# A change to a kernel

A Trainium2 kernel in Tile for eight cores. Each change is traced through the code before it is run; then its result is given, and at the end why.

## The inputs

From the reference program:

~~~python
kernel_name = 'mk_conv_preact_d1_conv_nhwc1024_a5e183'
_drawn_inputs = setup_float32
def setup_float32(seed: int = 0):
    np.random.seed(seed)
    _w = jnp.asarray
    def _rec_inputs():
        import jax
        import jax.numpy as jnp
        _gk = jax.random.key(0)
        x = -0.0002928 + 1 * jax.random.normal(jax.random.fold_in(_gk, 1), (2, 16, 128, 1024), jnp.float32)
        return x
    x = _rec_inputs()
    def _L0_conv_setup():
        import jax, jax.numpy as jnp
        import numpy as np
        EMBED_DIM = 1024
        NUM_HEADS = 16
        LB_HEADS = 8
        LA_HEADS = 8
        HEAD_DIM = EMBED_DIM // NUM_HEADS
        def _masked_attention(xf, Wq, Wk, Wv, lookahead):
            q = jnp.einsum('bnd,hed->bhne', xf, Wq)
            k = jnp.einsum('bnd,hed->bhne', xf, Wk)
            v = jnp.einsum('bnd,hed->bhne', xf, Wv)
            scale = 1.0 / jnp.sqrt(jnp.asarray(q.shape[-1], q.dtype))
            s = jnp.einsum('bhqe,bhke->bhqk', q, k) * scale
            n = s.shape[-1]
            i = jnp.arange(n)
            mask = i[:, None] <= i[None, :] if lookahead else i[:, None] >= i[None, :]
            s = jnp.where(mask, s, jnp.finfo(s.dtype).min)
            p = jax.nn.softmax(s, axis=-1)
            return jnp.einsum('bhqk,bhke->bhqe', p, v)
        key = jax.random.key(0)
        ks = jax.random.split(key, 8)
        B, T, F, D = (2, 16, 128, EMBED_DIM)
        def xavier(k, shape):
            fan_out, fan_in = (shape[-2], shape[-1])
            lim = float(np.sqrt(6.0 / (fan_in + fan_out)))
            return jax.random.uniform(k, shape, jnp.float32, -lim, lim)
        return {'x': jax.random.normal(ks[0], (B, T, F, D), jnp.float32), 'Wq_lb': xavier(ks[1], (LB_HEADS, HEAD_DIM, D)), 'Wk_lb': xavier(ks[2], (LB_HEADS, HEAD_DIM, D)), 'Wv_lb': xavier(ks[3], (LB_HEADS, HEAD_DIM, D)), 'Wq_la': xavier(ks[4], (LA_HEADS, HEAD_DIM, D)), 'Wk_la': xavier(ks[5], (LA_HEADS, HEAD_DIM, D)), 'Wv_la': xavier(ks[6], (LA_HEADS, HEAD_DIM, D)), 'Wo': xavier(ks[7], (D, D))}
    _L0_conv_all = _L0_conv_setup()
    _L0_conv_in = {k: v for k, v in _L0_conv_all.items() if k in ('Wq_lb', 'Wk_lb', 'Wv_lb', 'Wq_la', 'Wk_la', 'Wv_la', 'Wo', )}
    del _L0_conv_all
    return {
        "x": x,
        "L0_conv_Wq_lb": _L0_conv_in["Wq_lb"],
        "L0_conv_Wk_lb": _L0_conv_in["Wk_lb"],
        "L0_conv_Wv_lb": _L0_conv_in["Wv_lb"],
        "L0_conv_Wq_la": _L0_conv_in["Wq_la"],
        "L0_conv_Wk_la": _L0_conv_in["Wk_la"],
        "L0_conv_Wv_la": _L0_conv_in["Wv_la"],
        "L0_conv_Wo": _L0_conv_in["Wo"],
    }
def setup_float32(seed=0):
    import zlib
    import numpy as np
    out = dict(_drawn_inputs(seed))
    spreads = {}
    factors = {}
    for name, (base, spread) in spreads.items():
        noise = np.random.default_rng([zlib.crc32(name.encode()), seed]).standard_normal(out[name].shape)
        drawn = base * np.exp(spread * noise) if base else spread * noise
        out[name] = jnp.asarray(drawn.astype(out[name].dtype))
    for name, factor in factors.items():
        out[name] = (out[name] * factor).astype(out[name].dtype)
    return out
def setup_inputs():
    return {k: jnp.asarray(v).astype(jnp.bfloat16) for k, v in setup_float32(0).items()}
~~~

## The kernel

This version passes the check below.

~~~python
from concourse import bass, mybir
from concourse.masks import make_identity
BF = mybir.dt.bfloat16
F32 = mybir.dt.float32
ACT = mybir.ActivationFunctionType
OP = mybir.AluOpType
GROUPS = [list(range(8))]
def input_shard_spec():
    spec = {"x": ("core_a", None, None, None)}
    for w in ("Wq", "Wk", "Wv"):
        for side in ("lb", "la"):
            spec[f"L0_conv_{w}_{side}"] = (("core_b", "hbm"), None, None)
    return spec
def kernel(tc, ins, outs):
    nc = tc.nc
    x = ins["x"]
    out = outs[0]
    xf = x[0].rearrange("t p d -> (t p) d")
    with (
        tc.sbuf_pool(name="const", bufs=1) as const,
        tc.sbuf_pool(name="big", bufs=1) as big,
        tc.sbuf_pool(name="work", bufs=1) as work,
        tc.psum_pool(name="ps", bufs=1) as ps,
    ):
        ident = const.tile([128, 128], BF, name="ident")
        make_identity(nc, ident[:])
        gavg = const.tile([128, 128], F32, name="gavg")
        nc.vector.memset(gavg[:], 0.0)
        for g in range(4):
            nc.vector.memset(gavg[32 * g : 32 * g + 32, 32 * g : 32 * g + 32], 1.0 / 32.0)
        mhalf = const.tile([128, 1], F32, name="mhalf")
        nc.vector.memset(mhalf[:], -0.5)
        wT = {}
        for w, side in (("Wk", "lb"), ("Wq", "lb")):
            wT[w, side] = big.tile([128, 8, 128], BF, name=f"{w}{side}")
            nc.sync.dma_start_transpose(
                out=wT[w, side][:], in_=ins[f"L0_conv_{w}_{side}"].rearrange("h e d -> (h e) d")
            )
        xT = [big.tile([128, 2048], BF, name=f"xT{c}") for c in range(8)]
        for c in range(8):
            nc.sync.dma_start_transpose(out=xT[c][:], in_=xf[:, 128 * c : 128 * c + 128])
        wvT = big.tile([128, 8, 256], BF, name="wvT")
        for s, side in enumerate(("lb", "la")):
            nc.sync.dma_start_transpose(
                out=wvT[:, :, 128 * s : 128 * s + 128],
                in_=ins[f"L0_conv_Wv_{side}"].rearrange("h e d -> (h e) d"),
            )
        for w, side in (("Wk", "la"), ("Wq", "la")):
            wT[w, side] = big.tile([128, 8, 128], BF, name=f"{w}{side}")
            nc.sync.dma_start_transpose(
                out=wT[w, side][:], in_=ins[f"L0_conv_{w}_{side}"].rearrange("h e d -> (h e) d")
            )
        woT = big.tile([128, 8, 1024], BF, name="woT")
        nc.sync.dma_start_transpose(out=woT[:], in_=ins["L0_conv_Wo"][:, :])
        xres = big.tile([128, 2, 2, 1024], BF, name="xres")
        pid = nc.sync.partition_id()
        for t in range(2):
            for hh in range(2):
                src = x[0, bass.ds((pid % 4) * 2 + (8 * t + hh), 1), :, :]
                nc.sync.dma_start(
                    out=xres[64 * hh : 64 * hh + 64, t, :, :],
                    in_=src.rearrange("o (g j) f -> j (o g) f", g=2),
                )
        kT = [big.tile([128, 2048], BF, name=f"kT{t}") for t in range(2)]
        qT = [big.tile([128, 2048], BF, name=f"qT{t}") for t in range(2)]
        sA = [ps.tile([128, 2, 512], F32, name="s", bufs=2) for _ in range(2)]
        oA = [ps.tile([128, 512], F32, name="o", bufs=2) for _ in range(2)]
        gA = ps.tile([128, 512], F32, name="g", bufs=2)
        accs = [sA[0][:, 0, :], sA[0][:, 1, :], sA[1][:, 0, :], sA[1][:, 1, :], oA[0][:], oA[1][:], gA[:]]
        jobs = [("Wk", 0), ("Wq", 0), ("Wk", 1), ("Wq", 1), ("Wk", 2), ("Wq", 2), ("Wk", 3)]
        stat_ps = ps.tile([128, 8, 2], F32, name="g", bufs=2)
        junk = work.tile([128, 1024], BF, name="junk")
        for c in range(8):
            st = work.tile([128, 2, 6], F32, name="st", bufs=3)
            mv = work.tile([128, 2], F32, name="mv", bufs=3)
            sm = work.tile([128, 2], F32, name="sm", bufs=3)
            for i in range(2):
                nc.vector.bn_stats(out=st[:, i, :], in_=xT[c][:, 512 * i : 512 * i + 512])
            nc.scalar.activation(junk[:], xT[c][:, 1024:2048], ACT.Square, accum_out=sm[:, 1:2])
            nc.scalar.activation(junk[:], xT[c][:, 1024:2048], ACT.Identity, accum_out=sm[:, 0:1])
            nc.vector.bn_aggr(out=mv[:], in_=st[:])
            cmb = work.tile([128, 2], F32, name="cmb", bufs=3)
            nc.vector.scalar_tensor_tensor(
                out=mv[:, 1:2], in0=mv[:, 0:1], scalar=mv[:, 0:1], in1=mv[:, 1:2], op0=OP.mult, op1=OP.add
            )
            nc.vector.tensor_scalar(out=mv[:], in0=mv[:], scalar1=0.5, scalar2=None, op0=OP.mult)
            nc.vector.scalar_tensor_tensor(
                out=cmb[:], in0=sm[:], scalar=1.0 / 2048.0, in1=mv[:], op0=OP.mult, op1=OP.add
            )
            nc.tensor.matmul(stat_ps[:, c, :], gavg[:], cmb[:], start=True, stop=True)
            gs = work.tile([128, 4], F32, name="gs", bufs=3)
            nc.vector.tensor_copy(gs[:, 0:2], stat_ps[:, c, :])
            nc.vector.tensor_scalar(
                out=gs[:, 2:3], in0=gs[:, 0:1], scalar1=gs[:, 0:1], scalar2=None, op0=OP.mult
            )
            nc.vector.scalar_tensor_tensor(
                out=gs[:, 1:2], in0=gs[:, 1:2], scalar=1e-5, in1=gs[:, 2:3], op0=OP.add, op1=OP.subtract
            )
            nc.gpsimd.tensor_tensor(out=gs[:, 2:3], in0=gs[:, 1:2], in1=mhalf[:], op=OP.pow)
            nc.vector.scalar_tensor_tensor(
                out=gs[:, 3:4], in0=gs[:, 0:1], scalar=-1.0, in1=gs[:, 2:3], op0=OP.mult, op1=OP.mult
            )
            nc.vector.tensor_scalar(
                out=xT[c][:, 0:1024], in0=xT[c][:, 0:1024], scalar1=gs[:, 2:3], scalar2=gs[:, 3:4],
                op0=OP.mult, op1=OP.add,
            )
            nc.gpsimd.tensor_scalar(
                out=xT[c][:, 1024:2048], in0=xT[c][:, 1024:2048], scalar1=gs[:, 2:3], scalar2=gs[:, 3:4],
                op0=OP.mult, op1=OP.add,
            )
            for (w, n), acc in zip(jobs, accs):
                nc.tensor.matmul(
                    acc, wT[w, "lb"][:, c, :], xT[c][:, 512 * n : 512 * n + 512], start=c == 0, stop=c == 7
                )
        for i, ((w, n), acc) in enumerate(zip(jobs, accs)):
            dst = (kT if w == "Wk" else qT)[0][:, 512 * n : 512 * n + 512]
            if i % 2 == 0:
                nc.scalar.copy(dst, acc)
            else:
                nc.vector.tensor_copy(dst, acc)
        def project(w, t, n):
            acc = ps.tile([128, 512], F32, name="g", bufs=2)
            for c in range(8):
                nc.tensor.matmul(
                    acc[:], wT[w, ("lb", "la")[t]][:, c, :], xT[c][:, 512 * n : 512 * n + 512],
                    start=c == 0, stop=c == 7,
                )
            nc.vector.tensor_copy((kT if w == "Wk" else qT)[t][:, 512 * n : 512 * n + 512], acc[:])
        vv = [big.tile([128, 4, 65], BF, name=f"v{i}") for i in range(16)]
        for i in range(16):
            nc.gpsimd.memset(vv[i][:, :, 64:65], 1.0)
        def project_v(i):
            acc = ps.tile([128, 512], F32, name="g", bufs=2)
            for c in range(8):
                nc.tensor.matmul(
                    acc[:, 0:256], xT[c][:, 128 * i : 128 * i + 128], wvT[:, c, :], start=c == 0, stop=c == 7
                )
            nc.vector.tensor_copy(vv[i][:, :, 0:64], acc[:, 0:256].rearrange("p (h e) -> p h e", h=4))
        rec = big.tile([128, 16, 4], F32, name="rec")
        oT = [[big.tile([128, 8, 2, 64], BF, name=f"oT{t}{g}") for g in range(2)] for t in range(2)]
        def attend(t, qc):
            o = [ps.tile([128, 512], F32, name="o", bufs=2) for _ in range(2)]
            kts = list(range(0, 4 * qc + 4)) if t == 0 else list(range(4 * qc, 16))
            first = [True, True]
            plan = []
            for kt in kts:
                i = kt - 4 * qc
                if 0 <= i < 4:
                    lo, hi = (128 * i, 512) if t == 0 else (0, 128 * i + 128)
                else:
                    lo, hi = 0, 512
                plan.append((kt, i, lo, hi))
            for kt, i, lo, hi in plan:
                s = ps.tile([128, 2, 512], F32, name="s", bufs=2)
                for h in range(2):
                    nc.tensor.matmul(
                        s[:, h, lo:hi],
                        kT[t][64 * h : 64 * h + 64, 128 * kt : 128 * kt + 128],
                        qT[t][64 * h : 64 * h + 64, 512 * qc + lo : 512 * qc + hi],
                        start=True, stop=True,
                    )
                p = work.tile([128, 2, 512], BF, name="p", bufs=6)
                nc.scalar.activation(p[:, :, lo:hi], s[:, :, lo:hi], ACT.Exp, scale=0.125)
                if 0 <= i < 4:
                    d = 128 * i
                    sgn = 1 if t == 0 else -1
                    nc.gpsimd.affine_select(
                        out=p[:, :, d : d + 128], in_=p[:, :, d : d + 128], pattern=[[0, 2], [sgn, 128]],
                        compare_op=OP.is_ge, fill=0.0, base=0, channel_multiplier=-sgn,
                    )
                    z = None
                    if t == 0 and i % 2 == 1:
                        z = d - 128
                    if t == 1 and i % 2 == 0:
                        z = d + 128
                    if z is not None:
                        nc.gpsimd.memset(p[:, :, z : z + 128], 0.0)
                for h in range(2):
                    for m in range(2):
                        if 256 * m >= hi or 256 * m + 256 <= lo:
                            continue
                        for par in range(2):
                            gidx = 2 * m + par
                            nc.tensor.matmul(
                                o[h][:, 65 * gidx : 65 * gidx + 65],
                                p[:, h, 256 * m + par : 256 * m + 256 : 2],
                                vv[kt][:, 2 * t + h, :],
                                start=first[h], stop=kt == kts[-1], skip_group_check=True,
                            )
                            first[h] = False
            for h in range(2):
                ov = o[h][:, 0:260].rearrange("p (g e) -> p g e", g=4)
                r = rec[:, (t * 4 + qc) * 2 + h, :]
                nc.vector.reciprocal(r, ov[:, :, 64])
                on = work.tile([128, 4, 64], BF, name="on", bufs=4)
                nc.vector.tensor_tensor(
                    out=on[:], in0=ov[:, :, 0:64], in1=r.unsqueeze(2).broadcast_to([128, 4, 64]), op=OP.mult
                )
                tp = ps.tile([128, 2, 128], BF, name="g", bufs=2)
                for m in range(2):
                    nc.tensor.transpose(
                        tp[:, m, :], on[:, 2 * m : 2 * m + 2, :].rearrange("p g e -> p (g e)"), ident[:]
                    )
                j0 = 32 * (qc % 2)
                nc.vector.tensor_copy(
                    oT[t][qc // 2][:, :, h, j0 : j0 + 32].rearrange("p k j -> p j k"),
                    tp[:].rearrange("p m (j k) -> p (m j) k", k=8),
                )
        send = [[big.tile([128, 1024], BF, name=f"send{t}{g}") for g in range(2)] for t in range(2)]
        def output(t, g):
            for n in range(2):
                acc = ps.tile([128, 512], F32, name="g", bufs=2)
                for k in range(8):
                    nc.tensor.matmul(
                        acc[:], oT[t][g][:, k, :, :].rearrange("p h j -> p (h j)"),
                        woT[:, k, 512 * n : 512 * n + 512], start=k == 0, stop=k == 7,
                    )
                nc.vector.tensor_tensor(
                    out=send[t][g][:, 512 * n : 512 * n + 512], in0=acc[:],
                    in1=xres[:, t, g, 512 * n : 512 * n + 512], op=OP.add,
                )
        recv = [[big.tile([128, 8, 1024], BF, name=f"recv{t}{g}") for g in range(2)] for t in range(2)]
        def gather(cc, sem, t, g):
            n = cc.remote_dma_broadcast_einops(
                recv[t][g][:], send[t][g][:], remote_sem=sem, repeat="R p f -> S p R f"
            )
            cc.wait_inc(sem, n, acquire=[recv[t][g][:]])
            for b in range(2):
                for hh in range(2):
                    o4 = out[b, 8 * t : 8 * t + 8, 64 * g : 64 * g + 64, :].rearrange("(c h) j f -> h j c f", h=2)
                    nc.sync.dma_start(
                        out=o4[hh], in_=recv[t][g][64 * hh : 64 * hh + 64, 4 * b : 4 * b + 4, :]
                    )
        with tc.collective(
            replica_groups=GROUPS, shared_outs=[recv[t][g][:] for t in range(2) for g in range(2)], sems=4
        ) as cc:
            for qc in range(4):
                for i in range(4 * qc, 4 * qc + 4):
                    project_v(i)
                if qc == 3:
                    project("Wq", 0, 3)
                attend(0, qc)
                if qc % 2 == 1:
                    output(0, qc // 2)
                    gather(cc, cc.sems[qc // 2], 0, qc // 2)
                if qc == 0:
                    pass
            for n in range(4):
                project("Wk", 1, n)
            for n in range(4):
                project("Wq", 1, n)
            for qc in range(4):
                attend(1, qc)
                if qc % 2 == 1:
                    output(1, qc // 2)
                    gather(cc, cc.sems[2 + qc // 2], 1, qc // 2)
~~~

## The check

Each version is built for the chip and then run in the instruction-level simulator with its race detector on. The run must end, and the outputs must be finite and agree with the reference within bounds. A version can fail by a data race, a semaphore race, a deadlock, NaN or inf, wrong values, a read of memory that it has not written, or a refusal by the build. The simulator fills memory that was never written with NaN and refuses most reads of bytes that still belong to an earlier tile. Tile gives a tile its slot at its first write; tiles of one tag take their slots in the order in which the code first writes them, while other ready work may be reordered; a deadlock over slots is found when the kernel is built.

## Change 1, to the kernel above

~~~diff
--- before.py
+++ after.py
@@ -1,16 +1,45 @@
+from collections import deque
 from concourse import bass, mybir
 from concourse.masks import make_identity
 BF = mybir.dt.bfloat16
 F32 = mybir.dt.float32
 ACT = mybir.ActivationFunctionType
 OP = mybir.AluOpType
+ENG = mybir.EngineType
 GROUPS = [list(range(8))]
+SIDES = ("lb", "la")
+NS = 896
 def input_shard_spec():
     spec = {"x": ("core_a", None, None, None)}
     for w in ("Wq", "Wk", "Wv"):
-        for side in ("lb", "la"):
+        for side in SIDES:
             spec[f"L0_conv_{w}_{side}"] = (("core_b", "hbm"), None, None)
     return spec
+class Filler:
+    def __init__(self):
+        self.items = deque()
+        self.cost = 0.0
+    def add(self, name, gen, cost, front=False):
+        item = [name, gen, cost]
+        (self.items.appendleft if front else self.items.append)(item)
+        self.cost += cost
+    def _step(self):
+        item = self.items[0]
+        try:
+            c = next(item[1])
+            item[2] -= c
+            self.cost -= c
+            return c
+        except StopIteration:
+            self.cost -= item[2]
+            self.items.popleft()
+            return 0.0
+    def pull(self, budget):
+        while budget > 0 and self.items:
+            budget -= self._step()
+    def require(self, name):
+        while any(i[0] == name for i in self.items):
+            self._step()
 def kernel(tc, ins, outs):
     nc = tc.nc
     x = ins["x"]
@@ -22,145 +51,191 @@
         tc.sbuf_pool(name="work", bufs=1) as work,
         tc.psum_pool(name="ps", bufs=1) as ps,
     ):
-        ident = const.tile([128, 128], BF, name="ident")
-        make_identity(nc, ident[:])
-        gavg = const.tile([128, 128], F32, name="gavg")
-        nc.vector.memset(gavg[:], 0.0)
-        for g in range(4):
-            nc.vector.memset(gavg[32 * g : 32 * g + 32, 32 * g : 32 * g + 32], 1.0 / 32.0)
-        mhalf = const.tile([128, 1], F32, name="mhalf")
-        nc.vector.memset(mhalf[:], -0.5)
+        def w2(name):
+            return ins[f"L0_conv_{name}"].rearrange("h e d -> (h e) d")
         wT = {}
-        for w, side in (("Wk", "lb"), ("Wq", "lb")):
-            wT[w, side] = big.tile([128, 8, 128], BF, name=f"{w}{side}")
-            nc.sync.dma_start_transpose(
-                out=wT[w, side][:], in_=ins[f"L0_conv_{w}_{side}"].rearrange("h e d -> (h e) d")
-            )
+        def load_w(w, t):
+            wT[w, t] = big.tile([128, 8, 128], BF, name=f"{w}{t}")
+            nc.sync.dma_start_transpose(out=wT[w, t][:], in_=w2(f"{w}_{SIDES[t]}"))
         xT = [big.tile([128, 2048], BF, name=f"xT{c}") for c in range(8)]
-        for c in range(8):
+        def load_x(c):
             nc.sync.dma_start_transpose(out=xT[c][:], in_=xf[:, 128 * c : 128 * c + 128])
-        wvT = big.tile([128, 8, 256], BF, name="wvT")
-        for s, side in enumerate(("lb", "la")):
-            nc.sync.dma_start_transpose(
-                out=wvT[:, :, 128 * s : 128 * s + 128],
-                in_=ins[f"L0_conv_Wv_{side}"].rearrange("h e d -> (h e) d"),
-            )
-        for w, side in (("Wk", "la"), ("Wq", "la")):
-            wT[w, side] = big.tile([128, 8, 128], BF, name=f"{w}{side}")
-            nc.sync.dma_start_transpose(
-                out=wT[w, side][:], in_=ins[f"L0_conv_{w}_{side}"].rearrange("h e d -> (h e) d")
-            )
+        load_x(0)
+        load_x(1)
+        load_w("Wk", 0)
+        load_w("Wq", 0)
+        for c in range(2, 8):
+            load_x(c)
+        for w, t in (("Wv", 0), ("Wk", 1), ("Wq", 1), ("Wv", 1)):
+            load_w(w, t)
         woT = big.tile([128, 8, 1024], BF, name="woT")
         nc.sync.dma_start_transpose(out=woT[:], in_=ins["L0_conv_Wo"][:, :])
-        xres = big.tile([128, 2, 2, 1024], BF, name="xres")
+        xres = big.tile([128, 2, 4, 512], BF, name="xres")
         pid = nc.sync.partition_id()
         for t in range(2):
             for hh in range(2):
                 src = x[0, bass.ds((pid % 4) * 2 + (8 * t + hh), 1), :, :]
-                nc.sync.dma_start(
-                    out=xres[64 * hh : 64 * hh + 64, t, :, :],
-                    in_=src.rearrange("o (g j) f -> j (o g) f", g=2),
-                )
+                for n in range(2):
+                    p0 = 64 * n + 32 * hh
+                    nc.sync.dma_start(
+                        out=xres[p0 : p0 + 32, t, :, :],
+                        in_=src[:, :, 512 * n : 512 * n + 512].rearrange("o (g j) f -> j (o g) f", g=4),
+                    )
+        ident = const.tile([128, 128], BF, name="ident")
+        make_identity(nc, ident[:])
+        gA_ = const.tile([128, 128], F32, name="gA_")
+        gB_ = const.tile([128, 128], F32, name="gB_")
+        for m, v in ((gA_, NS / 2048.0 / 32.0), (gB_, 1.0 / (2048.0 * 32.0))):
+            nc.vector.memset(m[:], 0.0)
+            for g in range(4):
+                nc.vector.memset(m[32 * g : 32 * g + 32, 32 * g : 32 * g + 32], v)
+        epsv = const.tile([128, 2], F32, name="epsv")
+        nc.vector.memset(epsv[:], 0.0)
+        nc.vector.memset(epsv[:, 1:2], 1e-5)
+        mhalf = const.tile([128, 1], F32, name="mhalf")
+        nc.vector.memset(mhalf[:], -0.5)
+        vv = [[big.tile([128, 2, 65], BF, name=f"v{t}_{i}") for i in range(16)] for t in range(2)]
+        for t in range(2):
+            for i in range(16):
+                nc.gpsimd.memset(vv[t][i][:, :, 64:65], 1.0)
         kT = [big.tile([128, 2048], BF, name=f"kT{t}") for t in range(2)]
         qT = [big.tile([128, 2048], BF, name=f"qT{t}") for t in range(2)]
         sA = [ps.tile([128, 2, 512], F32, name="s", bufs=2) for _ in range(2)]
         oA = [ps.tile([128, 512], F32, name="o", bufs=2) for _ in range(2)]
         gA = ps.tile([128, 512], F32, name="g", bufs=2)
+        stat = ps.tile([128, 8, 2], F32, name="g", bufs=2)
         accs = [sA[0][:, 0, :], sA[0][:, 1, :], sA[1][:, 0, :], sA[1][:, 1, :], oA[0][:], oA[1][:], gA[:]]
         jobs = [("Wk", 0), ("Wq", 0), ("Wk", 1), ("Wq", 1), ("Wk", 2), ("Wq", 2), ("Wk", 3)]
-        stat_ps = ps.tile([128, 8, 2], F32, name="g", bufs=2)
-        junk = work.tile([128, 1024], BF, name="junk")
-        for c in range(8):
-            st = work.tile([128, 2, 6], F32, name="st", bufs=3)
-            mv = work.tile([128, 2], F32, name="mv", bufs=3)
-            sm = work.tile([128, 2], F32, name="sm", bufs=3)
-            for i in range(2):
-                nc.vector.bn_stats(out=st[:, i, :], in_=xT[c][:, 512 * i : 512 * i + 512])
-            nc.scalar.activation(junk[:], xT[c][:, 1024:2048], ACT.Square, accum_out=sm[:, 1:2])
-            nc.scalar.activation(junk[:], xT[c][:, 1024:2048], ACT.Identity, accum_out=sm[:, 0:1])
-            nc.vector.bn_aggr(out=mv[:], in_=st[:])
-            cmb = work.tile([128, 2], F32, name="cmb", bufs=3)
-            nc.vector.scalar_tensor_tensor(
-                out=mv[:, 1:2], in0=mv[:, 0:1], scalar=mv[:, 0:1], in1=mv[:, 1:2], op0=OP.mult, op1=OP.add
+        junk = work.tile([128, 2048 - NS], BF, name="junk")
+        gs = [work.tile([128, 3], F32, name=f"gs{c}") for c in range(8)]
+        def normalise(c):
+            nc.vector.tensor_scalar(
+                out=xT[c][:], in0=xT[c][:], scalar1=gs[c][:, 0:1], scalar2=gs[c][:, 2:3],
+                op0=OP.subtract, op1=OP.mult,
             )
-            nc.vector.tensor_scalar(out=mv[:], in0=mv[:], scalar1=0.5, scalar2=None, op0=OP.mult)
-            nc.vector.scalar_tensor_tensor(
-                out=cmb[:], in0=sm[:], scalar=1.0 / 2048.0, in1=mv[:], op0=OP.mult, op1=OP.add
-            )
-            nc.tensor.matmul(stat_ps[:, c, :], gavg[:], cmb[:], start=True, stop=True)
-            gs = work.tile([128, 4], F32, name="gs", bufs=3)
-            nc.vector.tensor_copy(gs[:, 0:2], stat_ps[:, c, :])
-            nc.vector.tensor_scalar(
-                out=gs[:, 2:3], in0=gs[:, 0:1], scalar1=gs[:, 0:1], scalar2=None, op0=OP.mult
-            )
-            nc.vector.scalar_tensor_tensor(
-                out=gs[:, 1:2], in0=gs[:, 1:2], scalar=1e-5, in1=gs[:, 2:3], op0=OP.add, op1=OP.subtract
-            )
-            nc.gpsimd.tensor_tensor(out=gs[:, 2:3], in0=gs[:, 1:2], in1=mhalf[:], op=OP.pow)
-            nc.vector.scalar_tensor_tensor(
-                out=gs[:, 3:4], in0=gs[:, 0:1], scalar=-1.0, in1=gs[:, 2:3], op0=OP.mult, op1=OP.mult
-            )
-            nc.vector.tensor_scalar(
-                out=xT[c][:, 0:1024], in0=xT[c][:, 0:1024], scalar1=gs[:, 2:3], scalar2=gs[:, 3:4],
-                op0=OP.mult, op1=OP.add,
-            )
-            nc.gpsimd.tensor_scalar(
-                out=xT[c][:, 1024:2048], in0=xT[c][:, 1024:2048], scalar1=gs[:, 2:3], scalar2=gs[:, 3:4],
-                op0=OP.mult, op1=OP.add,
-            )
+        def kq(c):
             for (w, n), acc in zip(jobs, accs):
                 nc.tensor.matmul(
-                    acc, wT[w, "lb"][:, c, :], xT[c][:, 512 * n : 512 * n + 512], start=c == 0, stop=c == 7
-                )
-        for i, ((w, n), acc) in enumerate(zip(jobs, accs)):
-            dst = (kT if w == "Wk" else qT)[0][:, 512 * n : 512 * n + 512]
-            if i % 2 == 0:
-                nc.scalar.copy(dst, acc)
-            else:
-                nc.vector.tensor_copy(dst, acc)
+                    acc, wT[w, 0][:, c, :], xT[c][:, 512 * n : 512 * n + 512], start=c == 0, stop=c == 7
+                )
+        with tc.manual_schedule(engines={ENG.PE, ENG.DVE, ENG.Activation}):
+            for c in range(8):
+                st = work.tile([128, 2, 6], F32, name="st", bufs=3)
+                mv = work.tile([128, 2], F32, name="mv", bufs=3)
+                sm = work.tile([128, 2], F32, name="sm", bufs=3)
+                nc.scalar.activation(junk[:], xT[c][:, NS:], ACT.Square, accum_out=sm[:, 1:2])
+                nc.scalar.activation(junk[:], xT[c][:, NS:], ACT.Identity, accum_out=sm[:, 0:1])
+                for i in range(2):
+                    nc.vector.bn_stats(out=st[:, i, :], in_=xT[c][:, NS // 2 * i : NS // 2 * (i + 1)])
+                nc.vector.bn_aggr(out=mv[:], in_=st[:])
+                nc.vector.scalar_tensor_tensor(
+                    out=mv[:, 1:2], in0=mv[:, 0:1], scalar=mv[:, 0:1], in1=mv[:, 1:2], op0=OP.mult, op1=OP.add
+                )
+                nc.tensor.matmul(stat[:, c, :], gA_[:], mv[:], start=True, stop=False)
+                nc.tensor.matmul(stat[:, c, :], gB_[:], sm[:], start=False, stop=True)
+                if c:
+                    normalise(c - 1)
+                    kq(c - 1)
+                nc.vector.tensor_tensor(out=gs[c][:, 0:2], in0=stat[:, c, :], in1=epsv[:], op=OP.add)
+                nc.vector.scalar_tensor_tensor(
+                    out=gs[c][:, 1:2], in0=gs[c][:, 0:1], scalar=gs[c][:, 0:1], in1=gs[c][:, 1:2],
+                    op0=OP.mult, op1=OP.subtract, reverse1=True,
+                )
+                nc.gpsimd.tensor_tensor(out=gs[c][:, 2:3], in0=gs[c][:, 1:2], in1=mhalf[:], op=OP.pow)
+            normalise(7)
+            kq(7)
+            for i, ((w, n), acc) in enumerate(zip(jobs, accs)):
+                dst = (kT if w == "Wk" else qT)[0][:, 512 * n : 512 * n + 512]
+                if i % 2 == 0:
+                    nc.scalar.copy(dst, acc)
+                else:
+                    nc.vector.tensor_copy(dst, acc)
+        MM = 0.265
         def project(w, t, n):
             acc = ps.tile([128, 512], F32, name="g", bufs=2)
             for c in range(8):
                 nc.tensor.matmul(
-                    acc[:], wT[w, ("lb", "la")[t]][:, c, :], xT[c][:, 512 * n : 512 * n + 512],
-                    start=c == 0, stop=c == 7,
-                )
-            nc.vector.tensor_copy((kT if w == "Wk" else qT)[t][:, 512 * n : 512 * n + 512], acc[:])
-        vv = [big.tile([128, 4, 65], BF, name=f"v{i}") for i in range(16)]
-        for i in range(16):
-            nc.gpsimd.memset(vv[i][:, :, 64:65], 1.0)
-        def project_v(i):
+                    acc[:], wT[w, t][:, c, :], xT[c][:, 512 * n : 512 * n + 512], start=c == 0, stop=c == 7
+                )
+                if c == 7:
+                    nc.vector.tensor_copy((kT if w == "Wk" else qT)[t][:, 512 * n : 512 * n + 512], acc[:])
+                yield MM
+        def project_v(t, n):
+            for i in range(4 * n, 4 * n + 4):
+                acc = ps.tile([128, 512], F32, name="g", bufs=2)
+                for c in range(8):
+                    nc.tensor.matmul(
+                        acc[:, 0:128], xT[c][:, 128 * i : 128 * i + 128], wT["Wv", t][:, c, :],
+                        start=c == 0, stop=c == 7,
+                    )
+                    if c == 7:
+                        nc.vector.tensor_copy(
+                            vv[t][i][:, :, 0:64], acc[:, 0:128].rearrange("p (h e) -> p h e", h=2)
+                        )
+                    yield MM / 4
+        oT = {}
+        recv = {}
+        send = {}
+        def output(cc, sem, t, qc):
             acc = ps.tile([128, 512], F32, name="g", bufs=2)
-            for c in range(8):
-                nc.tensor.matmul(
-                    acc[:, 0:256], xT[c][:, 128 * i : 128 * i + 128], wvT[:, c, :], start=c == 0, stop=c == 7
-                )
-            nc.vector.tensor_copy(vv[i][:, :, 0:64], acc[:, 0:256].rearrange("p (h e) -> p h e", h=4))
-        rec = big.tile([128, 16, 4], F32, name="rec")
-        oT = [[big.tile([128, 8, 2, 64], BF, name=f"oT{t}{g}") for g in range(2)] for t in range(2)]
-        def attend(t, qc):
-            o = [ps.tile([128, 512], F32, name="o", bufs=2) for _ in range(2)]
-            kts = list(range(0, 4 * qc + 4)) if t == 0 else list(range(4 * qc, 16))
-            first = [True, True]
-            plan = []
-            for kt in kts:
-                i = kt - 4 * qc
-                if 0 <= i < 4:
-                    lo, hi = (128 * i, 512) if t == 0 else (0, 128 * i + 128)
-                else:
-                    lo, hi = 0, 512
-                plan.append((kt, i, lo, hi))
-            for kt, i, lo, hi in plan:
-                s = ps.tile([128, 2, 512], F32, name="s", bufs=2)
+            for k in range(8):
+                for n in range(2):
+                    nc.tensor.matmul(
+                        acc[64 * n : 64 * n + 64, :], oT[t, qc][:, k, :, :].rearrange("p h j -> p (h j)"),
+                        woT[:, k, 512 * n : 512 * n + 512], start=k == 0, stop=k == 7, skip_group_check=True,
+                    )
+                if k == 7:
+                    nc.vector.tensor_tensor(
+                        out=send[t, qc][:], in0=acc[:], in1=xres[:, t, qc, :], op=OP.add,
+                    )
+                    gather(cc, sem, t, qc)
+                yield MM
+        def gather(cc, sem, t, qc):
+            r = recv[t, qc]
+            n = cc.remote_dma_broadcast_einops(r[:], send[t, qc][:], remote_sem=sem, repeat="R p f -> S p R f")
+            cc.wait_inc(sem, n, acquire=[r[:]])
+            for b in range(2):
+                o5 = out[b, 8 * t : 8 * t + 8, 32 * qc : 32 * qc + 32, :].rearrange(
+                    "(c h) j (n f) -> n h j c f", h=2, n=2
+                )
+                for n in range(2):
+                    for hh in range(2):
+                        p0 = 64 * n + 32 * hh
+                        nc.sync.dma_start(out=o5[n, hh], in_=r[p0 : p0 + 32, 4 * b : 4 * b + 4, :])
+        rec = big.tile([128, 8, 2, 4], F32, name="rec")
+        def tiles_of(t, qc):
+            rng = {}
+            for i in range(4):
+                rng[i] = (128 * i, 512) if t == 0 else (0, 128 * i + 128)
+            order = (0, 1, 3, 2) if t == 0 else (3, 2, 0, 1)
+            a, b, c, d = order
+            full = range(0, 4 * qc) if t == 0 else range(4 * qc + 4, 16)
+            tiles = [[(kt, 0, 512, 0)] for kt in full]
+            tiles.append([(4 * qc + a, *rng[a], 0)])
+            wb = rng[b][1] - rng[b][0]
+            tiles.append([(4 * qc + b, *rng[b], 0), (4 * qc + c, *rng[c], wb)])
+            tiles.append([(4 * qc + d, *rng[d], 0)])
+            return tiles
+        def scores(t, qc, tile_):
+            s = ps.tile([128, 2, 512], F32, name="s", bufs=2)
+            width = 0
+            for kt, lo, hi, col in tile_:
                 for h in range(2):
                     nc.tensor.matmul(
-                        s[:, h, lo:hi],
+                        s[:, h, col : col + hi - lo],
                         kT[t][64 * h : 64 * h + 64, 128 * kt : 128 * kt + 128],
                         qT[t][64 * h : 64 * h + 64, 512 * qc + lo : 512 * qc + hi],
                         start=True, stop=True,
                     )
-                p = work.tile([128, 2, 512], BF, name="p", bufs=6)
-                nc.scalar.activation(p[:, :, lo:hi], s[:, :, lo:hi], ACT.Exp, scale=0.125)
+                width = col + hi - lo
+            return s, width
+        def softmax_part(t, qc, tile_, s, width):
+            res = []
+            segs = []
+            for kt, lo, hi, col in tile_:
+                p = work.tile([128, 2, 512], BF, name="p", bufs=8)
+                nc.scalar.activation(p[:, :, lo:hi], s[:, :, col : col + hi - lo], ACT.Exp, scale=0.125)
+                i = kt - 4 * qc
                 if 0 <= i < 4:
                     d = 128 * i
                     sgn = 1 if t == 0 else -1
@@ -168,89 +243,114 @@
                         out=p[:, :, d : d + 128], in_=p[:, :, d : d + 128], pattern=[[0, 2], [sgn, 128]],
                         compare_op=OP.is_ge, fill=0.0, base=0, channel_multiplier=-sgn,
                     )
-                    z = None
-                    if t == 0 and i % 2 == 1:
-                        z = d - 128
-                    if t == 1 and i % 2 == 0:
-                        z = d + 128
+                    z = d - 128 if (t == 0 and i % 2 == 1) else d + 128 if (t == 1 and i % 2 == 0) else None
                     if z is not None:
                         nc.gpsimd.memset(p[:, :, z : z + 128], 0.0)
+                res.append((kt, lo, hi, p))
+            return res
+        def weighted(t, qc, parts, o, state):
+            for kt, lo, hi, p in parts:
+                state["left"] -= 1
                 for h in range(2):
                     for m in range(2):
                         if 256 * m >= hi or 256 * m + 256 <= lo:
                             continue
                         for par in range(2):
-                            gidx = 2 * m + par
+                            g = 2 * m + par
                             nc.tensor.matmul(
-                                o[h][:, 65 * gidx : 65 * gidx + 65],
-                                p[:, h, 256 * m + par : 256 * m + 256 : 2],
-                                vv[kt][:, 2 * t + h, :],
-                                start=first[h], stop=kt == kts[-1], skip_group_check=True,
+                                o[h][:, 65 * g : 65 * g + 65], p[:, h, 256 * m + par : 256 * m + 256 : 2],
+                                vv[t][kt][:, h, :], start=state["first"][h], stop=state["left"] == 0,
+                                skip_group_check=True,
                             )
-                            first[h] = False
+                            state["first"][h] = False
+        def finish(t, qc, o):
+            ons = []
             for h in range(2):
                 ov = o[h][:, 0:260].rearrange("p (g e) -> p g e", g=4)
-                r = rec[:, (t * 4 + qc) * 2 + h, :]
+                r = rec[:, t * 4 + qc, h, :]
                 nc.vector.reciprocal(r, ov[:, :, 64])
                 on = work.tile([128, 4, 64], BF, name="on", bufs=4)
                 nc.vector.tensor_tensor(
                     out=on[:], in0=ov[:, :, 0:64], in1=r.unsqueeze(2).broadcast_to([128, 4, 64]), op=OP.mult
                 )
-                tp = ps.tile([128, 2, 128], BF, name="g", bufs=2)
-                for m in range(2):
-                    nc.tensor.transpose(
-                        tp[:, m, :], on[:, 2 * m : 2 * m + 2, :].rearrange("p g e -> p (g e)"), ident[:]
-                    )
-                j0 = 32 * (qc % 2)
-                nc.vector.tensor_copy(
-                    oT[t][qc // 2][:, :, h, j0 : j0 + 32].rearrange("p k j -> p j k"),
-                    tp[:].rearrange("p m (j k) -> p (m j) k", k=8),
-                )
-        send = [[big.tile([128, 1024], BF, name=f"send{t}{g}") for g in range(2)] for t in range(2)]
-        def output(t, g):
-            for n in range(2):
-                acc = ps.tile([128, 512], F32, name="g", bufs=2)
-                for k in range(8):
-                    nc.tensor.matmul(
-                        acc[:], oT[t][g][:, k, :, :].rearrange("p h j -> p (h j)"),
-                        woT[:, k, 512 * n : 512 * n + 512], start=k == 0, stop=k == 7,
-                    )
-                nc.vector.tensor_tensor(
-                    out=send[t][g][:, 512 * n : 512 * n + 512], in0=acc[:],
-                    in1=xres[:, t, g, 512 * n : 512 * n + 512], op=OP.add,
-                )
-        recv = [[big.tile([128, 8, 1024], BF, name=f"recv{t}{g}") for g in range(2)] for t in range(2)]
-        def gather(cc, sem, t, g):
-            n = cc.remote_dma_broadcast_einops(
-                recv[t][g][:], send[t][g][:], remote_sem=sem, repeat="R p f -> S p R f"
-            )
-            cc.wait_inc(sem, n, acquire=[recv[t][g][:]])
-            for b in range(2):
-                for hh in range(2):
-                    o4 = out[b, 8 * t : 8 * t + 8, 64 * g : 64 * g + 64, :].rearrange("(c h) j f -> h j c f", h=2)
-                    nc.sync.dma_start(
-                        out=o4[hh], in_=recv[t][g][64 * hh : 64 * hh + 64, 4 * b : 4 * b + 4, :]
-                    )
-        with tc.collective(
-            replica_groups=GROUPS, shared_outs=[recv[t][g][:] for t in range(2) for g in range(2)], sems=4
-        ) as cc:
-            for qc in range(4):
-                for i in range(4 * qc, 4 * qc + 4):
-                    project_v(i)
-                if qc == 3:
-                    project("Wq", 0, 3)
-                attend(0, qc)
-                if qc % 2 == 1:
-                    output(0, qc // 2)
-                    gather(cc, cc.sems[qc // 2], 0, qc // 2)
-                if qc == 0:
-                    pass
+                ons.append(on)
+            def flip():
+                tp = ps.tile([128, 2, 2, 128], BF, name="g", bufs=2)
+                for h in range(2):
+                    for m in range(2):
+                        nc.tensor.transpose(
+                            tp[:, h, m, :], ons[h][:, 2 * m : 2 * m + 2, :].rearrange("p g e -> p (g e)"), ident[:]
+                        )
+                oT[t, qc] = work.tile([128, 8, 2, 32], BF, name="oT", bufs=3)
+                for h in range(2):
+                    nc.vector.tensor_copy(
+                        oT[t, qc][:, :, h, :].rearrange("p k j -> p j k"),
+                        tp[:, h].rearrange("p m (j k) -> p (m j) k", k=8),
+                    )
+            return flip
+        chunks = [(0, 0), (0, 1), (0, 2), (0, 3), (1, 3), (1, 2), (1, 1), (1, 0)]
+        for t, qc in chunks:
+            send[t, qc] = big.tile([128, 512], BF, name=f"send{t}{qc}")
+            recv[t, qc] = big.tile([128, 8, 512], BF, name=f"recv{t}{qc}")
+        with (
+            tc.collective(replica_groups=GROUPS, shared_outs=[r[:] for r in recv.values()], sems=8) as cc,
+            tc.manual_schedule(engines={ENG.PE}),
+        ):
+            fill = Filler()
             for n in range(4):
-                project("Wk", 1, n)
-            for n in range(4):
-                project("Wq", 1, n)
-            for qc in range(4):
-                attend(1, qc)
-                if qc % 2 == 1:
-                    output(1, qc // 2)
-                    gather(cc, cc.sems[2 + qc // 2], 1, qc // 2)
+                fill.add(f"V0{n}", project_v(0, n), 8 * MM)
+                if n == 1:
+                    fill.add("Wq03", project("Wq", 0, 3), 8 * MM)
+            for n in (3, 2, 1, 0):
+                fill.add(f"Wk1{n}", project("Wk", 1, n), 8 * MM)
+                fill.add(f"Wq1{n}", project("Wq", 1, n), 8 * MM)
+                fill.add(f"V1{n}", project_v(1, n), 8 * MM)
+            batches = []
+            for ci, (t, qc) in enumerate(chunks):
+                tl = tiles_of(t, qc)
+                if t == 1:
+                    tl = tl[-3:] + tl[:-3]
+                for b0 in range(0, len(tl), 2):
+                    batches.append((ci, t, qc, tl[b0 : b0 + 2], b0 + 2 >= len(tl)))
+            future_wo = 8 * 8 * MM
+            pend = None
+            flips = []
+            oacc = {}
+            def drain_batch(pb):
+                nonlocal future_wo
+                ci, t, qc, parts, last = pb
+                fill.require(f"V{t}{qc}")
+                if ci not in oacc:
+                    oacc[ci] = (
+                        [ps.tile([128, 512], F32, name="o", bufs=2) for _ in range(2)],
+                        {"first": [True, True], "left": (4 * qc + 4) if t == 0 else (16 - 4 * qc)},
+                    )
+                o, state = oacc[ci]
+                for pr in parts:
+                    weighted(t, qc, pr, o, state)
+                if last:
+                    flips.append((t, qc, finish(t, qc, o), ci))
+            for bi, (ci, t, qc, tl, last) in enumerate(batches):
+                if t == 0 and qc == 3:
+                    fill.require("Wq03")
+                if t == 1:
+                    fill.require(f"Wk1{qc}")
+                    fill.require(f"Wq1{qc}")
+                ss = [scores(t, qc, tl_) for tl_ in tl]
+                parts = [softmax_part(t, qc, tl_, *s) for tl_, s in zip(tl, ss)]
+                ready, flips[:] = flips[:], []
+                for ft, fq, flip, fci in ready:
+                    flip()
+                    fill.add(f"O{ft}{fq}", output(cc, cc.sems[fci], ft, fq), 8 * MM, front=bi > len(batches) - 4)
+                    future_wo -= 8 * MM
+                if pend is not None:
+                    drain_batch(pend)
+                left = len(batches) - bi
+                fill.pull((fill.cost + future_wo - 8 * MM) / left)
+                pend = (ci, t, qc, parts, last)
+            drain_batch(pend)
+            fill.pull(1e9)
+            for ft, fq, flip, fci in flips:
+                flip()
+                fill.add(f"O{ft}{fq}", output(cc, cc.sems[fci], ft, fq), 8 * MM)
+            fill.pull(1e9)
~~~

### Trace

1. The diff in order.
 - Head: `deque`, `ENG`, `SIDES`, `NS = 896`, and a `Filler` FIFO of generators.
 - Loads: `wvT` becomes `wT["Wv", t]`, and the order of the transposes changes. `xres` becomes [128, 2, 4, 512].
 - Constants: `gA_`, `gB_` and `epsv` replace `gavg`. `vv` is split by side.
 - Statistics: split at 896, two accumulating matmuls into `stat`, normalisation one step late, under `manual_schedule` for PE, DVE and Activation.
 - `project`, `project_v` and `output` become generators, each holding a "g" slot. `output` works per `qc`, into two 64-partition halves.
 - `gather` works per `qc`, with 8 semaphores.
 - `tiles_of`, `scores`, `softmax_part`, `weighted` and `finish` replace `attend`. `oT` becomes a work tile with `bufs=3`.
 - The main loop runs over batches with PE in manual order.

2. Loads and `xres`. Rows `p0 = 64n + 32hh` take j = 0..31, and position 32*qc + j with columns 512n.. lands in `xres[p0 + j, t, qc]`. `send` has partition 64n + 32h + j, so the two agree. Both sides of the DMA are [32, 4, 512]. In `gather`, `o5[n, hh]` is [32, 4, 512] and matches `r[p0 : p0 + 32, 4b : 4b + 4, :]`.

3. Statistics. `mv` becomes (mean, E[x²]) over 896 columns. `gA_` weights it by 896/2048/32 and `gB_` weights the sums over 1152 columns by 1/(2048*32), which gives the group mean and second moment. Does `start=True` for column c damage earlier columns? It clears bits, not data, over the bank, as the Trainium skill's PSUM page states, and each earlier column pair is already complete. With `reverse1`, `gs[:, 1:2]` is (E[x²] + eps) − mean². The power of −0.5 is taken on GpSimd over SBUF operands. `normalise` subtracts the mean and then multiplies.

4. Manual order in this phase. At c = 1 DVE meets `normalise(0)`, which needs `gs[0][:, 2:3]`; its GpSimd producer depends only on trip 0. PE then runs `kq(0)`. No cycle arises. `gA` and `stat` hold both "g" slots, and both are freed once the evacuations and the trip 7 `gs` read are done.

5. Score tiles. For t = 0 the ranges are i=0 (0,512), i=1 (128,512) at col 0 with i=3 (384,512) at col 384, and i=2 (256,512). Widths 384 + 128 fill one bank per head. For t = 1 the mirror is (0,512), (0,384) + (0,128), (0,256). Does `weighted` read unwritten `p` columns? i=1 reads from 0 and `z = 0` zeroes 0..127; i=3 skips m=0 and `z = 256` zeroes 256..383. For t = 1, i=2 zeroes 384..511 and i=0 zeroes 128..255. All the bytes read are written.

6. Accumulation in `o`. The first part of each chunk covers 0..512: a full tile or i=0 for t = 0, and i=3 for t = 1 through `tl[-3:] + tl[:-3]`. The first matmul per head clears the bits, and the other three column groups overwrite. `left` starts at 4qc+4 or 16−4qc, which equals the number of parts.

7. Other slots. "s" holds two tiles per batch, freed by the exps. `p` has at most 3 tiles per batch, so two batches hold 6 of 8. "on" has 2 per chunk, read by the flip two batches later. "o" is freed by `finish` before the next chunk writes.

8. `front=bi > len(batches) - 4`. Batch counts per chunk are 2, 4, 6, 8, 2, 4, 6, 8, total 40. Last batches are bi = 1, 5, 11, 19, 21, 25, 31, 39. Each is drained one batch later and flipped in the batch after that: flips at bi = 3, 7, 13, 21, 23, 27, 33, and the eighth after the loop. `front` needs bi ≥ 37, where no flip occurs. Every output therefore goes to the back of the FIFO, and only one filler item can be partial at a time.

9. Lifetime of `oT`. `oT[t, qc] = work.tile([128, 8, 2, 32], BF, name="oT", bufs=3)` is first written in `flip` and last read by `output`. Is an output emitted before the fourth flip? The queue starts with V00, V01, Wq03, V02, V03 and 12 items of side 1: 17 items of 8*MM. O00 is appended at bi = 3 behind those left. It starts only after all 17 are exhausted.

10. Pull rate. `fill.pull((fill.cost + future_wo - 8 * MM) / left)` at bi = 0 is (17 + 8 − 1) items over 40 batches, 0.6 item each. Adding an output raises `cost` and lowers `future_wo` equally, so the rate stays near 0.6. The `require` calls ask for 1 item at bi = 1, 2 at bi = 3, 4 at bi = 7, 5 at bi = 13, 7 at bi = 20 and 8 at bi = 21, so they hardly run ahead of the pull. By the flip at bi = 21 about 12.6 items are done, at bi = 23 about 14, at bi = 27 about 16. O00 finishes only near bi = 30.

11. Consequence. At bi = 21 the fourth `oT` is first written while (0,0), (0,1) and (0,2) hold the three slots, all awaiting outputs later in the PE order. Could work move past it? DVE is not manual here, so other evacuations can proceed while this copy waits, but its `tp` keeps one of the two "g" slots.

12. Following that. At bi = 21 and 22 the filler can still use the other "g" slot. At bi = 23 the flip of (1,3) needs a "g" slot for another `tp`. If a partial projection holds the second slot, the transpose blocks PE ahead of that projection's remaining matmuls. Otherwise this `tp` takes the slot, its copy also waits for `oT`, and the next accumulator finds none. Under `manual_schedule(engines={ENG.PE})` O00 cannot pass the blocked instruction. The cycle is: O00 waits for earlier PE work, that work for "g", "g" for the `oT` copy, the copy for O00.

13. Remaining places. `output` writes partitions 0..63 and 64..127 of one bank, so its two `start` flags clear different quadrants. SBUF is about 185 KiB against 208. Semaphore indices 0..7 are distinct.

14. Weighing. Shapes, masks, arithmetic and PSUM flags close. The three-slot `oT` against outputs queued behind all 17 projections does not: six flips precede the first output's completion, and the fixed PE order closes the cycle on every schedule. A slot deadlock, found at build, is forecast.

Verdict before the run: it deadlocks (chance of passing: 9 in 100).

### Result

The version deadlocked.

~~~text
concourse.bass_interp.DeadlockException: Deadlock detected!
Tile oT_1378 (needed by I-1379, InstTensorCopy from kernel.py::286) is waiting for a slot of tag 'oT' (without tag= or offset=, a tile's tag is its name) of pool 'work' (bufs=3); all of that tag's slots are held by oT_1062, oT_625, oT_815.
Tile g_1474 (needed by I-1475, InstMatmult from kernel.py::281) is waiting for a slot of tag 'g' (without tag= or offset=, a tile's tag is its name) of pool 'ps' (bufs=2); all of that tag's slots are held by g_1373, g_1458.
If the tiles on a line above must be live at the same time, raise bufs= for their tag or give some of them another tag.
Core 0, ins I-1380, InstTensorCopy from kernel.py::286 deadlocked waiting for instruction I-1379, InstTensorCopy from kernel.py::286 to start in instruction I-1380
Core 0, ins I-1476, InstMatmult from kernel.py::281 deadlocked waiting for instruction I-1475, InstMatmult from kernel.py::281 to start in instruction I-1476
Core 0, ins I-1477, InstMatmult from kernel.py::281 deadlocked waiting for instruction I-1476, InstMatmult from kernel.py::281 to start in instruction I-1477
Core 0, ins I-1480, InstTensorCopy from kernel.py::286 deadlocked waiting for instruction I-1476, InstMatmult from kernel.py::281 to complete in instruction I-1480
Core 0, ins I-1480, InstTensorCopy from kernel.py::286 deadlocked waiting for instruction I-1478, InstMatmult from kernel.py::281 to complete in instruction I-1480
Core 0, ins I-1480, InstTensorCopy from kernel.py::286 deadlocked waiting for instruction I-1475, InstMatmult 
~~~

## Trying a fix

Steps 9 to 12 found this fault: oT_1378 needs a fourth slot of 'oT' (bufs=3), and g_1474 waits behind g_1373 and g_1458. A repair can supply a slot for every waiting chunk; eight slots cover all eight and keep the filler's order.

~~~diff
--- before.py
+++ after.py
@@ -282,5 +282,5 @@
                             tp[:, h, m, :], ons[h][:, 2 * m : 2 * m + 2, :].rearrange("p g e -> p (g e)"), ident[:]
                         )
-                oT[t, qc] = work.tile([128, 8, 2, 32], BF, name="oT", bufs=3)
+                oT[t, qc] = work.tile([128, 8, 2, 32], BF, name="oT", bufs=8)
                 for h in range(2):
                     nc.vector.tensor_copy(
~~~

Eight `oT` tiles meet eight slots, so no flip's copy waits for an output, and each `tp` gives its "g" slot back. One partial filler item and one `tp` then fit the two "g" slots. Each slot takes 1 KiB per partition, so the cost is 5 KiB; a recount gives about 195 KiB of 208. The remaining risk is a fault in values or in the eight gathers that the deadlock hid, which the trace does not suggest. Chance of passing: 88 in 100.

The patched version passed the check.

The run confirms that eight "oT" slots end the deadlock and that the values hold; the patched version was not run on a chip. The patch cures the fault, keeps the change whole and adds no order, for 5 KiB per partition. Six slots may do, since six in-loop flips precede the end of the first `output`, but no run tested that. Queueing outputs earlier in the `Filler` is another place to mend.

## Why change 1 failed

A slot is taken at a tile's first write and freed only after its last access, so a write beyond `bufs` must wait for an earlier tile's reader. Such a wait is harmless unless that reader itself stands behind the waiting work. Here it does: the fourth flip's copy keeps a "g" slot, the next flip's transpose waits for a "g" slot, and the first `output` comes after that transpose in the fixed PE order. In this order `bufs` must therefore cover every `oT` tile whose flip is followed by another flip's transpose before the first `output` ends. The check's text gives the first half; the deadlock message, which lists the tiles that still hold slots, bears out the second. Before the change four separately named `oT` tiles in `big` needed no rotation, and `output` was called directly after every second `attend`.

On a chip. The build stops while the instructions are being ordered, so no program exists and nothing reaches a chip.

The trace in hindsight. The forecast of a deadlock was right. Steps 8 to 12 decided it, and their counts recount correctly. The message bears out the first branch of step 12, in which the next flip's transpose finds both "g" slots held. That the second of these is held by a partial projection remains likely, since the message does not name its work.

Step 13 is false in "about 185 KiB": the tiles sum to about 189 KiB before padding. With five more `oT` slots the patched version needs about 194, still under 208.

The passing run supports the closings on masks, statistics, `send` layout and PSUM flags in steps 2 to 6 and 13; no second fault showed.

To carry over. When a tile written now is read by work queued for later, count how many such writes are issued before the first queued reader and compare that with `bufs`. If the count is larger, ask whether the reader can still run while the write waits; it deadlocks where the reader stands behind that write, or behind a slot that the waiting work keeps, as can happen where `manual_schedule` fixes the engine's order.
